# A change to a kernel

A Trainium2 kernel in raw Bass. Each change is traced through the code before it is run; then its result is given, and at the end why.

## The inputs

From the reference program:

~~~python
kernel_name = 'mk_adj_resnorm_d4_adj_r2_64a9f6'
~~~

The reference program's inputs, by name, type and shape:

~~~text
x: float32 [64, 128, 128]
adj: int32 [64, 128, 128]
nodemask: float32 [64, 128]
L0_gnn_W_fwd: float32 [128, 128]
L0_gnn_W_bwd: float32 [128, 128]
L0_gnn_W_loop: float32 [128, 128]
L0_gnn_Wg_fwd: float32 [128, 128]
L0_gnn_Wg_bwd: float32 [128, 128]
L0_gnn_Wg_loop: float32 [128, 128]
L0_gnn_b_fwd: float32 [39, 128]
L0_gnn_b_bwd: float32 [39, 128]
L0_gnn_b_loop: float32 [1, 128]
L0_gnn_bg_fwd: float32 [39, 128]
L0_gnn_bg_bwd: float32 [39, 128]
L0_gnn_bg_loop: float32 [1, 128]
L1_gnn_W: float32 [128, 128]
L1_gnn_a_1: float32 [128, 1]
L1_gnn_a_2: float32 [128, 1]
L1_gnn_a_12: float32 [128, 128]
L1_gnn_W_1: float32 [128, 128]
L1_gnn_W_2: float32 [128, 128]
L2_gnn_Wq: float32 [128, 128]
L2_gnn_bq: float32 [128]
L2_gnn_Wk: float32 [128, 128]
L2_gnn_bk: float32 [128]
L2_gnn_Wv: float32 [128, 128]
L2_gnn_bv: float32 [128]
L2_gnn_Wo: float32 [128, 128]
L2_gnn_bo: float32 [128]
L3_gnn_W: float32 [128, 128]
L3_gnn_a: float32 [32]
~~~

## The kernel

This version passes the check below. Parts that the changes do not touch are left out, as marked.

~~~python
from contextlib import ExitStack
import concourse.bass as bass
from concourse import mybir
F32 = mybir.dt.float32
BF16 = mybir.dt.bfloat16
I32 = mybir.dt.int32
ALU = mybir.AluOpType
ACT = mybir.ActivationFunctionType
AX = mybir.AxisListType
GRAPHS, N, D = 64, 128, 128
LAYERS = 4
G = 4
BATCHES = GRAPHS // G
W = G * D
HEADS = 8
HD = D // HEADS
HP = 32
HQ = 4
ALPHA = 0.2
EPS = 1e-5
MASKED = -1e30
LOWEST = -3e38
REL_LAST = 40
RELS = REL_LAST - 1
def need(eng, sem, value):
    if not isinstance(value, int) or value > 0:
        eng.wait_ge(sem, value)
def need_or(eng, sem, value, before, count):
    if isinstance(value, int) and value <= 0:
        eng.wait_ge(before, count)
    else:
        eng.wait_ge(sem, value)
AHEAD, BEHIND = 4, 14
LAP, EARLY = 6, 1
def graph(t):
    return 0 <= t < GRAPHS
def real(b):
    return not isinstance(b, int) or 0 <= b < BATCHES
def every_batch(eng, body, before=False, after=0):
    for b in range(-1 if before else 0, BATCHES + after):
        body(b, b % 2, b // 2)
def later_layers(layer1, layer2, layer3):
    for t in range(BATCHES + 1):
        layer1(t)
    for t in range(-4, 0):
        layer2(t)
    for t in range(3):
        layer1(BATCHES + 1 + t)
        layer2(t)
    two_layers(layer2, layer3)
def two_layers(layer2, layer3):
    for t in range(3, GRAPHS):
        layer2(t)
    for t in range(GRAPHS + BEHIND):
        layer2(GRAPHS + t)
        layer3(t)
def build(nc, t, out):
    ctx = ExitStack()
    with ctx:
        def sb(name, shape, dt=F32):
            return ctx.enter_context(nc.sbuf_tensor(name, shape, dt))
        sems = {}
        def sem(name):
            if name not in sems:
                sems[name] = ctx.enter_context(nc.semaphore(name))
            return sems[name]
        quad = ctx.enter_context(nc.psum_tensor("quad", [128, 2048], F32))
        pair = [quad[:, i * 1024:i * 1024 + 1024] for i in range(2)]
        pair += [ctx.enter_context(nc.psum_tensor(f"pair{i}", [128, 1024], F32))[:] for i in range(2, 4)]
        bank = [pair[i // 2][:, i % 2 * 512:i % 2 * 512 + 512] for i in range(8)]
        def cols(i, n=D):
            return slice(i * n, i * n + n)
        identf = sb("identf", [128, 128])
        identb = sb("identb", [128, 128], BF16)
        center = sb("center", [128, 128])
        headmask = sb("headmask", [128, HEADS])
        sel1 = sb("sel1", [128, HEADS * 128], BF16)
        sel2 = sb("sel2", [128, HEADS * 128], BF16)
        neghalf = sb("neghalf", [128, G])
        NAT = ["L0_gnn_W_loop", "L0_gnn_Wg_loop", "L1_gnn_W", "L1_gnn_a_12", "L2_gnn_Wq", "L2_gnn_Wk",
               "L2_gnn_Wv", "L2_gnn_Wo", "L3_gnn_W", "L0_gnn_W_fwd", "L0_gnn_Wg_fwd", "L0_gnn_W_bwd",
               "L0_gnn_Wg_bwd"]
        nat_all = sb("nat_all", [128, len(NAT) * 128])
        nat = {n: nat_all[:, cols(i)] for i, n in enumerate(NAT)}
        hg_w = {k: sb(f"hg_w_{k}", [128, 2 * D]) for k in ("loop", "fwd", "bwd")}
        hg_bias = sb("hg_bias", [128, 2 * D])
        bias_rest = sb("bias_rest", [128, 2 * D])
        bias_part = sb("bias_part", [128, 2 * D], BF16)
        bias3 = sb("bias3", [128, 4 * D], BF16)
        ones = sb("ones", [128, 128], BF16)
        minus_one = sb("minus_one", [128, 1])
        act_warm = sb("act_warm", [128, 1])
        a_cols = sb("a_cols", [128, 2])
        qk_bias = sb("qk_bias", [128, 4])
        evenodd = sb("evenodd", [128, 2])
        bk2 = sb("bk2", [128, 2])
        bvo = sb("bvo", [128, D])
        bo2 = sb("bo2", [128, D])
        bo_row = sb("bo_row", [128, D])
        a3_row = sb("a3_row", [128, 2 * HD])
        w12 = sb("w12", [128, 2 * D])
        w12c = sb("w12c", [128, 2 * D])
        w1T = sb("w1T", [128, 128])
        a12T = sb("a12T", [128, 128])
        a12w = sb("a12w", [128, 128])
        bil = sb("bil", [128, 128])
        wa1 = sb("wa1", [128, 128])
        gT = {k: sb(f"gT_{k}", [128, 128]) for k in ("loop", "fwd", "bwd")}
        qT_w = sb("qT_w", [128, 128])
        kT_w = sb("kT_w", [128, 128])
        vT_w = sb("vT_w", [128, 128])
        oT_w = sb("oT_w", [128, 128])
        a3_prod = sb("a3_prod", [128, 2 * D])
        a3_sum = sb("a3_sum", [128, 2 * HEADS])
        wh_w = sb("wh_w", [128, D + 2 * HEADS])
        X = sb("X", [128, GRAPHS * D])
        mask1 = sb("mask1", [128, GRAPHS * N], BF16)
        mask2 = sb("mask2", [128, GRAPHS * N], BF16)
        top = sb("top", [128, BATCHES])
        topmost = sb("topmost", [128, 1])
        toprow = sb("toprow", [1, 1])
        flag = sb("flag", [1, 1], I32)
        gx = sb("gx", [128, D])[:]
        xg = sb("xg", [128, D])
        xT = [sb(f"xT{s}", [128, W]) for s in range(2)]
        yb = [sb(f"yb{s}", [128, W]) for s in range(4)]
        bn = [sb(f"bn{s}", [128, G * 6]) for s in range(2)]
        mv = [sb(f"mv{s}", [128, G * 2]) for s in range(2)]
        rstd = [sb(f"rstd{s}", [128, G]) for s in range(2)]
        loopm = [sb(f"loopm{s}", [128, W]) for s in range(2)]
        hg = [sb(f"hg{s}", [128, 2 * W]) for s in range(2)]
        vals = [sb(f"vals{s}", [128, W]) for s in range(2)]
        work = [sb(f"work{s}", [128, 2 * W]) for s in range(2)]
        uT = [hg[s][:, 0:W] for s in range(2)]
        y2 = [hg[s][:, W:2 * W] for s in range(2)]
        small_t = vals
        lk = [work[s][:, 0:W] for s in range(2)]
        e1 = loopm
        pT1 = [work[s][:, W:2 * W] for s in range(2)]
        elu = [sb(f"elu{s}", [128, W]) for s in range(2)]
        xw1 = [sb(f"xw1{s}", [128, W]) for s in range(2)]
        z1 = [sb(f"z1{s}", [128, W]) for s in range(2)]
        nm1 = [sb(f"nm1{s}", [128, G]) for s in range(2)]
        den1 = [sb(f"den1{s}", [128, G]) for s in range(2)]
        rd1 = [sb(f"rd1{s}", [128, G]) for s in range(2)]
        y2x = [sb(f"y2x{s}", [128, G * (D + 1)]) for s in range(2)]
        qT = [uT[s] for s in range(2)]
        arena = sb("arena", [128, 16 * W])
        adj = arena[:].bitcast(I32)
        P2 = [arena[:, cols(i, 2 * W)] for i in range(3)]
        pT2 = [arena[:, cols(3 + i, 2 * W)] for i in range(2)]
        kk = [arena[:, cols(5 + i, 2 * W)] for i in range(2)]
        on = [arena[:, cols(14 + i, W)] for i in range(2)]
        onT = y2[0]
        RING3 = [work[0][:], work[1][:], P2[1], P2[2], P2[0]]
        t3 = kk
        vx = [sb(f"vx{s}", [128, G * HEADS * HP]) for s in range(2)]
        nmx2 = [sb(f"nmx2{i}", [128, HEADS]) for i in range(2)]
        rd3 = [sb(f"rd3{i}", [128, HEADS]) for i in range(2)]
        oT = [sb(f"oT{i}", [128, 2 * N]) for i in range(2)]
        eT = [sb(f"eT{s}", [128, W], BF16) for s in range(2)]
        ep = sb("ep", [128, G * 128], BF16)
        block = ctx.enter_context(nc.Block())
        def v3(ap, a):
            return ap.rearrange("p (a c) -> p a c", a=a)
        def x_of(b):
            return X[:, bass.ts(b, W)]
        def adj_of(b):
            return adj[:, bass.ts(b, W)]
        def heads_of(mask, b, g):
            return mask[:, bass.ts(G * b + g, N)].unsqueeze(1).broadcast_to([128, HQ, N])
        def terms_of(b):
            return mask1[:, bass.ts(b % 2, (G - 1) * HEADS * N)]
        def y_of(L, b):
            return yb[(b + 2) % 4 if L == 3 else b % 2]
        def z_of(g, n):
            return bank[6 + g // 2][:, g % 2 * (D + 1):g % 2 * (D + 1) + n]
        def first_k(b):
            return bank[1] if b < 0 else bank[7]
        def first_q(b):
            return bank[5] if b < 0 else bank[7]
        def rows_of(t):
            return RING3[t % 5]
        def pv_bank(g):
            return bank[6] if g < GRAPHS - 1 else bank[4]
        def proj(t):
            return bank[0] if t < 0 else bank[6]
        def out_bank(b):
            return bank[5] if b == BATCHES - 2 else bank[6]
        prep = []
        def add(dst, lhsT, rhs=None, after=-1):
            prep.append((dst, lhsT, rhs, after))
            return len(prep) - 1
# ... lines 194 to 216 left out
        def prep_bank(i):
            return bank[(1, 2, 6, 7)[i % 4]]
        def prep_copies(eng, copy, steps):
            for i in steps:
                dst = prep[i][0]
                eng.wait_ge(sem("prep_mm"), i + 1)
                copy(dst, prep_bank(i)[:, 0:dst.shape[-1]]).then_inc(sem("prep"), 1)
        def prep_pe(pe, steps):
            for i in steps:
                dst, lhsT, rhs, after = prep[i]
                need(pe, sem("prep"), max(after + 1, i - 3))
                o = prep_bank(i)[:, 0:dst.shape[-1]]
                if rhs is None:
                    last = nc.tensor.transpose(o, lhsT, identf[:])
                else:
                    last = nc.tensor.matmul(o, lhsT, rhs, start=True, stop=True)
                last.then_inc(sem("prep_mm"), 1)
            pe.wait_ge(sem("prep"), steps[-1] + 1)
# ... lines 235 to 240 left out
        rel = sb("rel", [128, 1])
        gmv, gbn, gln = mv[0][:, 0:2], bn[0][:, 0:6], vals[0][:, 2 * D:2 * D + 3]
        STEPS = GRAPHS * (RELS + 1)
        def read_flag(eng):
            eng.wait_ge(sem("flag_set"), 1)
            return eng.value_load(flag[0:1, 0:1], min_val=0, max_val=1)
        def if_general(eng, value, body):
            with eng.If(value > 0):
                eng.wait_ge(sem("L0_norm_done"), BATCHES)
                body(eng)
                eng.wait_ge(sem("G_again"), 16 * BATCHES)
        def general_steps(eng, step, bias=None):
            step(0, 0, True, 0)
            with eng.Fori(1, GRAPHS) as g:
                step(g, g, True, 0)
            with eng.Fori(0, RELS) as r:
                if bias:
                    bias(r)
                with eng.Fori(0, GRAPHS) as g:
                    step(GRAPHS * (r + 1) + g, g, False, r)
        def general_sync(sp, value):
            def body(sp):
                def bias(r):
                    sp.wait_ge(sem("G_hg"), GRAPHS * (r + 1))
                    for i, n in enumerate(("b_fwd", "bg_fwd", "b_bwd", "bg_bwd")):
                        src = t[f"L0_gnn_{n}"][bass.ds(r, 1), :].rearrange("a d -> (a d)").partition_broadcast(128)
                        sp.dma_start(gbias[:, cols(i)], src).then_inc(sem("G_bias"), 16)
                def load(i, g, loop, r):
                    need(sp, sem("G_sum"), i)
                    sp.dma_start(gx, t["x"][bass.ds(g, 1)].rearrange("g n d -> (g n) d")).then_inc(sem("G_x"), 16)
                    sp.dma_start(ga, t["adj"][bass.ds(g, 1)].rearrange("g n d -> (g n) d")).then_inc(sem("G_adj"), 16)
                general_steps(sp, load, bias)
                def again(g):
                    sp.wait_ge(sem("G_sum"), STEPS)
                    need(sp, sem("G_y"), g)
                    sp.dma_start(gx, t["x"][bass.ds(g, 1)].rearrange("g n d -> (g n) d")).then_inc(sem("G_x"), 16)
                    sp.wait_ge(sem("G_norm"), g + 1)
                    sp.dma_start(X[:, bass.ts(g, D)], xg[:]).then_inc(sem("G_kept"), 16)
# ... lines 279 to 285 left out
        def find_flag(dve):
            dve.wait_ge(sem("top_mm"), 1)
            nc.vector.tensor_reduce(toprow[:], bank[0][0:1, 0:128], AX.X, ALU.max).then_inc(sem("top_set"), 1)
            dve.wait_ge(sem("top_set"), 2)
            nc.vector.tensor_scalar(flag[:], toprow[:], 1.0, None, ALU.is_ge).then_inc(sem("flag_set"), 1)
        def general_dve(dve, value):
            def body(dve):
# ... lines 293 to 295 left out
                def bias(r):
                    dve.wait_ge(sem("G_onehot"), GRAPHS * (r + 1))
                    dve.wait_ge(sem("G_bias"), 64 * (r + 1))
                    nc.vector.tensor_scalar(rel[:], rel[:], 1.0, None, ALU.add).then_inc(sem("G_rel"), 1)
                def step(i, g, loop, r):
                    dve.wait_ge(sem("G_adj"), 16 * (i + 1))
# ... lines 302 to 304 left out
                    if not loop:
                        dve.wait_ge(sem("G_rel"), r + 3)
                        nc.vector.tensor_scalar(onehot[:, 0:N], bank[1][:, 0:N], rel[:], None, ALU.is_equal)
                    nc.vector.tensor_scalar(onehot[:, N:2 * N], gaf, rel[:], None, ALU.is_equal).then_inc(sem("G_onehot"), 1)
                    dve.wait_ge(sem("G_hg_mm"), i + 1)
                    if loop:
# ... lines 311 to 325 left out
                def norm(g):
# ... lines 327 to 331 left out
                    dve.wait_ge(sem("G_y"), g + 1)
                    nc.vector.bn_stats(gbn, yb[0][:, 0:D])
                    dve.drain()
                    nc.vector.bn_aggr(gmv, gbn)
                    dve.drain()
                    nc.vector.tensor_scalar(gln[:, 0:1], gmv[:, 0:1], -1.0, None, ALU.mult)
                    nc.vector.tensor_scalar(gln[:, 1:2], gmv[:, 1:2], EPS, None, ALU.add).then_inc(sem("G_stats"), 1)
                norm(0)
                with dve.Fori(1, GRAPHS) as g:
                    norm(g)
            if_general(dve, value, body)
        def masks_of_heads(dve):
            dve.wait_ge(sem("params"), sems["n_params"])
            dve.wait_ge(sem("pool_ready"), 1)
            nc.vector.tensor_reduce(evenodd[:], headmask[:].rearrange("p (a b) -> p b a", b=2), AX.X, ALU.add)\
              .then_inc(sem("kmask_set"), 1)
            dve.wait_ge(sem("kmask_set"), 1)
            nc.vector.tensor_scalar(bk2[:], evenodd[:], qk_bias[:, 1:2], None, ALU.mult).then_inc(sem("kmask_set"), 1)
        def late_weights(dve):
            dve.wait_ge(sem("prep"), bvo_at + 1)
            nc.vector.tensor_tensor(bo2[:], bvo[:], bo_row[:], ALU.add).then_inc(sem("bo_set"), 1)
            for half in range(2):
                nc.vector.tensor_tensor(v3(a3_prod[:, cols(half)], HEADS), v3(nat["L3_gnn_W"], HEADS),
                                        a3_row[:, cols(half, HD)].unsqueeze(1).broadcast_to([128, HEADS, HD]), ALU.mult)\
                  .then_inc(sem("dve_set"), 1)
            nc.vector.tensor_copy(wh_w[:, 0:D], nat["L3_gnn_W"])
            dve.wait_ge(sem("dve_set"), 5)
            nc.vector.tensor_reduce(a3_sum[:], v3(a3_prod[:], 2 * HEADS), AX.X, ALU.add).then_inc(sem("dve_set"), 1)
            dve.wait_ge(sem("dve_set"), 6)
            nc.vector.tensor_copy(wh_w[:, D:D + HEADS], a3_sum[:, HEADS:2 * HEADS])
            nc.vector.tensor_copy(wh_w[:, D + HEADS:], a3_sum[:, 0:HEADS])
        def general_act(act, value):
            def body(act):
                prep_copies(act, nc.scalar.copy, range(usual, len(prep)))
                def step(i, g, loop, r):
                    act.wait_ge(sem("G_hg"), i + 1)
                    gate = v3(ghg, 4)[:, 1:(2 if loop else 4):2, :]
                    nc.scalar.activation(gate, gate, ACT.Sigmoid).then_inc(sem("G_gate"), 1)
                general_steps(act, step)
            if_general(act, value, body)
        def general_pe(pe, value):
            def body(pe):
                prep_pe(pe, range(usual, len(prep)))
                def step(i, g, loop, r):
                    mm = nc.tensor.matmul
                    pe.wait_ge(sem("G_x"), 16 * (i + 1))
                    pe.wait_ge(sem("G_adjf"), i + 1)
                    nc.tensor.transpose(bank[0][:, 0:128], gx, identf[:])
                    nc.tensor.transpose(bank[1][:, 0:128], gaf, identf[:]).then_inc(sem("G_T_mm"), 1)
                    pe.wait_ge(sem("G_onehot"), i + 1)
                    if loop:
                        mm(bank[2][:, 0:2 * D], gxT, hg_w["loop"][:], start=True, stop=True).then_inc(sem("G_hg_mm"), 1)
                    else:
                        mm(bank[2][:, 0:2 * D], gxT, hg_w["fwd"][:], start=True, stop=True)
                        mm(bank[2][:, 2 * D:4 * D], gxT, hg_w["bwd"][:], start=True, stop=True).then_inc(sem("G_hg_mm"), 1)
                    pe.wait_ge(sem("G_vals"), i + 1)
                    if loop:
                        mm(bank[3][:, 0:D], onehot[:, N:2 * N], gvals[:, 0:D], start=True, stop=True).then_inc(sem("G_z_mm"), 1)
                    else:
                        mm(bank[3][:, 0:D], onehot[:, 0:N], gvals[:, 0:D], start=True, stop=False)
                        mm(bank[3][:, 0:D], onehot[:, N:2 * N], gvals[:, D:2 * D], start=False, stop=True).then_inc(sem("G_z_mm"), 1)
                general_steps(pe, step)
            if_general(pe, value, body)
        def general_pool(pool, value):
            def body(pool):
                def norm(g):
                    need(pool, sem("G_kept"), 16 * g)
                    pool.wait_ge(sem("G_stats"), g + 1)
                    nc.gpsimd.tensor_tensor(gln[:, 2:3], gln[:, 1:2], neghalf[:, 0:1], ALU.pow)
                    pool.drain()
                    nc.gpsimd.tensor_scalar(xg[:], yb[0][:, 0:D], gln[:, 0:1], gln[:, 2:3], ALU.add, ALU.mult)\
                      .then_inc(sem("G_norm"), 1)
                norm(0)
                with pool.Fori(1, GRAPHS) as g:
                    norm(g)
            if_general(pool, value, body)
        @block.sync
        def _(sp):
            for b in range(BATCHES):
                sp.dma_start(v3(x_of(b), G), t["x"][bass.ts(b, G)].rearrange("g n d -> n g d"))\
                  .then_inc(sem(f"x_loaded{b}"), 16)
                sp.dma_start(v3(adj_of(b), G), t["adj"][bass.ts(b, G)].rearrange("g n m -> n g m"))\
                  .then_inc(sem(f"adj_loaded{b}"), 16)
            general_sync(sp, read_flag(sp))
            sp.wait_ge(sem("pool_ready"), 1)
            sp.wait_ge(sem("L1_logits_mm"), BATCHES)
            for i in range(2 * (G - 1)):
                sp.dma_start(mask1[:, bass.ts(i, HEADS * N)], sel1[:]).then_inc(sem("L3_terms"), 16)
            sp.wait_ge(sem("L3_terms"), 32 * (G - 1))
            def terms(b):
                sp.wait_ge(sem("L3_eT"), b + 1)
                need(sp, sem("L3_s_mm"), G * (b - 1))
                for h in range(HEADS):
                    to = terms_of(b)[2 * HEADS + h:2 * HEADS + h + 65:32, :].rearrange("p (g c) -> p g c", g=G - 1)
                    sp.dma_start(to[:, :, cols(h)], eT[b % 2][h:h + 65:32, D:].rearrange("p (g c) -> p g c", g=G - 1))                      .then_inc(sem("L3_terms"), 16)
            for b in range(4):
                terms(b)
            for b in range(BATCHES):
                if real(b + 4):
                    terms(b + 4)
                sp.wait_ge(sem("L3_norm_done"), b + 1)
                sp.dma_start(out[bass.ts(b, G)].rearrange("g n d -> n g d"), v3(x_of(b), G)).then_inc(sem("stored"), 16)
            sp.wait_ge(sem("stored"), 16 * BATCHES)
        def norm_pow(pool, L, b, s, turn):
            pool.wait_ge(sem(f"L{L}_stats_done"), b + 1)
            nc.gpsimd.tensor_scalar(rstd[s][:], v3(mv[s][:], G)[:, :, 1], EPS, None, ALU.add)
            pool.drain()
            nc.gpsimd.tensor_tensor(rstd[s][:], rstd[s][:], neghalf[:], ALU.pow)
            pool.drain()
        def norm_scale(L, b, s, graphs):
            for g in graphs:
                last = nc.gpsimd.tensor_scalar(x_of(b)[:, cols(g)], y_of(L, b)[:, cols(g)], mv[s][:, 2 * g:2 * g + 1],
                                               rstd[s][:, g:g + 1], ALU.subtract, ALU.mult)
            if g == G - 1:
                last.then_inc(sem(f"L{L}_norm_done"), 1)
        def norm_pool(pool, L, b, s, turn):
            norm_pow(pool, L, b, s, turn)
            norm_scale(L, b, s, range(G))
        def y_slot_free(dve, L, b):
            if L == 3:
                if b in (2, 3):
                    dve.wait_ge(sem("L2_norm_done"), BATCHES - 3 + b)
                need(dve, sem("L3_norm_done"), b - 3)
            elif b < 2:
                if L > 0:
                    dve.wait_ge(sem(f"L{L - 1}_norm_done"), BATCHES - 1 + b)
            else:
                dve.wait_ge(sem(f"L{L}_norm_done"), b - 1)
        def stats_nodes(dve, L, b, s, graphs):
            dve.wait_ge(sem(f"L{L}_y_done"), b + 1)
            for g in graphs:
                nc.vector.bn_stats(bn[s][:, cols(g, 6)], y_of(L, b)[:, cols(g)])
        def stats_done(dve, L, s):
            dve.drain()
            for g in range(G):
                last = nc.vector.bn_aggr(mv[s][:, cols(g, 2)], bn[s][:, cols(g, 6)])
            last.then_inc(sem(f"L{L}_stats_done"), 1)
        def stats_dve(dve, L, b, s):
            stats_nodes(dve, L, b, s, range(G))
            stats_done(dve, L, s)
        @block.gpsimd
        def _(pool):
            nc.gpsimd.memset(bias_rest[:], 0.0)
            nc.gpsimd.memset(minus_one[:], -1.0)
            nc.gpsimd.memset(identf[:], 0.0).then_inc(sem("pool_set"), 1)
            steps = 1
            pool.wait_ge(sem("pool_set"), steps)
            def select(out_, pattern, base, op=ALU.not_equal, fill=1.0, step=1):
                nonlocal steps
                nc.gpsimd.affine_select(out=out_, in_=out_, compare_op=op, fill=fill, base=base,
                                        pattern=pattern, channel_multiplier=step).then_inc(sem("pool_set"), 1)
                steps += 1
                pool.wait_ge(sem("pool_set"), steps)
            select(identf[:], [[-1, 128]], 0)
            nc.gpsimd.memset(ones[:], 1.0)
            nc.gpsimd.tensor_copy(identb[:], identf[:]).then_inc(sem("ident"), 1)
            nc.gpsimd.memset(neghalf[:], -0.5)
            for s in range(2):
                nc.gpsimd.memset(v3(y2x[s][:], G)[:, :, D:D + 1], 1.0)
            nc.gpsimd.memset(center[:], 0.0)
            nc.gpsimd.memset(headmask[:], 1.0)
            nc.gpsimd.memset(sel1[:], 0.0)
            nc.gpsimd.memset(sel2[:], 0.0).then_inc(sem("pool_set"), 1)
            steps += 1
            pool.wait_ge(sem("pool_set"), steps)
            select(headmask[:], [[-HD, HEADS]], 0, ALU.is_ge, 0.0)
            select(headmask[:], [[HD, HEADS]], HD - 1, ALU.is_ge, 0.0, -1)
            for part in range(3):
                select(sel2[:].rearrange("p (h c) -> p h c", h=HEADS), [[-1, HEADS], [0, 128]], -32 * part)
                select(sel1[:].rearrange("p (h c) -> p h c", h=HEADS), [[-1, HEADS], [0, 128]], -32 * part - HEADS)
            select(center[:], [[0, 128]], 1 - D, fill=-1.0)
            select(center[:], [[-1, 128]], 0)
            select(center[:], [[1, 128]], 2 - 2 * D, fill=0.0)
            nc.gpsimd.memset(ep[:], 0.0).then_inc(sem("pool_set"), 1)
            pool.wait_ge(sem("pool_set"), steps + 1)
            nc.gpsimd.memset(ep[:].rearrange("p (g q c) -> p g q c", g=G, q=4)[:, :, 0:3, 2 * HEADS:3 * HEADS], 1.0)\
              .then_inc(sem("pool_ready"), 1)
            def layer0(b, s, turn):
                if b == BATCHES - 1:
                    value.append(read_flag(pool))
                norm_pool(pool, 0, b, s, turn)
            value = []
            every_batch(pool, layer0)
            general_pool(pool, value[0])
            def layer1(t):
                b = t - 4
                if real(b):
                    norm_pow(pool, 1, b, b % 2, b // 2)
                b = t - 1
                if real(b):
                    p = v3(lk[b % 2], G)
                    pool.wait_ge(sem("L1_max"), b + 1)
                    nc.gpsimd.tensor_tensor(p, p, nm1[b % 2][:].unsqueeze(2).broadcast_to([128, G, N]), ALU.add)\
                      .then_inc(sem("L1_less_max"), 1)
                b = t - 3
                if real(b):
                    pool.wait_ge(sem("L1_elu"), b + 1)
                    nc.gpsimd.tensor_tensor(yb[b % 2][:], elu[b % 2][:], x_of(b), ALU.add)\
                      .then_inc(sem("L1_y_done"), 1)
                b = t - 4
                if real(b):
                    norm_scale(1, b, b % 2, range(G))
            def layer2(t):
                if graph(t):
                    pool.wait_ge(sem("L2_max"), t + 1)
                    nc.gpsimd.tensor_tensor(v3(P2[t % 3], HEADS), v3(P2[t % 3], HEADS),
                                            nmx2[t % 2][:].unsqueeze(2).broadcast_to([128, HEADS, N]), ALU.add)\
                      .then_inc(sem("L2_less_max"), 1)
                b, j = t // G, t % G
                if j == 2 and real(b):
                    if b == 0:
                        pool.wait_ge(sem("bo_set"), 1)
                    pool.wait_ge(sem("L2_xT_mm"), b + 1)
                    x = v3(x_of(b), G)
                    nc.gpsimd.tensor_tensor(x, x, bo2[:].unsqueeze(1).broadcast_to([128, G, D]), ALU.add)\
                      .then_inc(sem("L2_x_bo"), 1)
                b, j = t // G - 3, t % G
                if j == 3 and real(b):
                    norm_pow(pool, 2, b, b % 2, b // 2)
                    norm_scale(2, b, b % 2, (0, 1))
                if j == 0 and real(b - 1):
                    norm_scale(2, b - 1, (b - 1) % 2, (2, 3))
            def layer3(t):
                if graph(t - 1):
                    pool.wait_ge(sem("L3_max"), t)
                    p = rows_of(t - 1)
                    nc.gpsimd.tensor_tensor(v3(p, HEADS), v3(p, HEADS),
                                            nmx2[(t - 1) % 2][:].unsqueeze(2).broadcast_to([128, HEADS, N]), ALU.subtract)\
                      .then_inc(sem("L3_less_max"), 1)
                b, j = t // G, t % G
                if j == 0 and real(b - 2):
                    pool.wait_ge(sem("L3_on"), G * (b - 1))
                    y = y_of(3, b - 2)
                    nc.gpsimd.tensor_tensor(y[:], y[:], x_of(b - 2), ALU.add).then_inc(sem("L3_y_done"), 1)
                if j == 3 and real(b - 2):
                    norm_pow(pool, 3, b - 2, b % 2, b // 2)
                    norm_scale(3, b - 2, b % 2, (0, 1))
                if j == 0 and real(b - 3):
                    norm_scale(3, b - 3, (b - 3) % 2, (2, 3))
            later_layers(layer1, layer2, layer3)
        @block.scalar
        def _(act):
            def row(ap, n):
                return ap.rearrange("a n -> (a n)").partition_broadcast(128) if len(ap.shape) == 2 else ap.partition_broadcast(128)
            def col(ap):
                return ap.rearrange("n a -> n a") if len(ap.shape) == 2 else ap.unsqueeze(1)
            act.dma_start(nat["L0_gnn_W_loop"], t["L0_gnn_W_loop"][:, :]).then_inc(sem("L0_params"), 16)
            act.dma_start(nat["L0_gnn_Wg_loop"], t["L0_gnn_Wg_loop"][:, :]).then_inc(sem("L0_params"), 16)
            act.wait_ge(sem("pool_set"), 1)
            for part in range(3):
                at = slice(32 * part, 32 * part + 1)
                for half, n in enumerate(("b_loop", "bg_loop")):
                    act.dma_start(bias_rest[at, cols(half)], t[f"L0_gnn_{n}"][:, :]).then_inc(sem("bias_loaded"), 16)
            nc.scalar.activation(act_warm[:], minus_one[:], ACT.Sigmoid)
            loads = [(nat[n], t[n][:, :]) for n in NAT[2:]]
            loads += [(a_cols[:, 0:1], col(t["L1_gnn_a_1"])), (a_cols[:, 1:2], col(t["L1_gnn_a_2"])),
                      (w12[:, 0:D], t["L1_gnn_W_1"][:, :]), (w12[:, D:2 * D], t["L1_gnn_W_2"][:, :]),
                      (qk_bias[:, 0:1], col(t["L2_gnn_bq"])), (qk_bias[:, 1:2], col(t["L2_gnn_bk"])),
                      (qk_bias[:, 3:4], col(t["L2_gnn_bv"])), (bo_row[:], row(t["L2_gnn_bo"], D)),
                      (a3_row[:], row(t["L3_gnn_a"], 2 * HD)),
                      (hg_bias[:, 0:D], row(t["L0_gnn_b_loop"], D)), (hg_bias[:, D:2 * D], row(t["L0_gnn_bg_loop"], D))]
            sems["n_params"] = 16 * len(loads)
            prep_copies(act, nc.scalar.copy, range(first))
# ... lines 595 to 663 left out
                    for i in range(2):
                        nc.scalar.copy(v3(y2x[s][:], G)[:, 2 * i:2 * i + 2, 0:D], v3(bank[3 + 2 * i], 2)[:, :, cols(1)])
                    for i in range(2):
                        last = nc.scalar.activation(v3(xw1[s][:, cols(i, 2 * D)], 2), v3(bank[3 + 2 * i], 2)[:, :, cols(0)],
                                                    ACT.Identity, bias=minus_one[:])
                    last.then_inc(sem("L1_xw"), 1)
            def slope(t):
                if graph(t):
                    act.wait_ge(sem("L3_s_mm"), t + 1)
                    need(act, sem("L3_max"), t - 1)
                    nc.scalar.activation(t3[t % 2], pair[t % 2], ACT.Relu, scale=ALPHA - 1.0).then_inc(sem("L3_scaled"), 1)
            def layer2(t):
                b, j = t // G, t % G
                if GRAPHS <= t < GRAPHS + EARLY:
                    slope(t - GRAPHS)
                if j == 1 and real(b + 1):
                    act.wait_ge(sem("L2_xT_mm"), b + 2)
                    need(act, sem("L2_v_mm"), b)
                    nc.scalar.copy(xT[(b + 1) % 2][:], proj(t - 1)).then_inc(sem("L2_xT"), 1)
                if t in (GRAPHS - 3, GRAPHS + 1):
                    first = t - GRAPHS + 3 >> 2
                    act.wait_ge(sem("L3_xT_mm"), first + 1)
                    nc.scalar.copy(xT[first][:], bank[6]).then_inc(sem("L3_xT"), 1)
                if t == GRAPHS - 1:
                    act.wait_ge(sem("L3_eT_mm"), 1)
                    nc.scalar.copy(eT[0][:], bank[7].bitcast(BF16)[:, 0:W]).then_inc(sem("L3_eT"), 1)
                if t == GRAPHS:
                    act.wait_ge(sem("L3_v_mm"), 1)
                    act.wait_ge(sem("L2_pv_mm"), GRAPHS - G)
                    nc.scalar.copy(vx[0][:].rearrange("p (a c) -> p a c", c=HP)[:, :, 0:HD],
                                   v3(bank[7], G * HEADS)).then_inc(sem("L3_v"), 1)
                if j == 1 and real(b):
                    act.wait_ge(sem("L2_v_mm"), b + 1)
                    need(act, sem("L2_pv_mm"), G * (b - 1))
                    nc.scalar.copy(vx[b % 2][:].rearrange("p (a c) -> p a c", c=HP)[:, :, 0:HD],
                                   v3(bank[7], G * HEADS)).then_inc(sem("L2_v"), 1)
                if j == 2 and real(b + 1):
                    act.wait_ge(sem("L2_k_mm"), b + 2)
                    need(act, sem("L2_s_mm"), G * b)
                    if b == -1:
                        act.wait_ge(sem("kmask_set"), 2)
                        act.wait_ge(sem("mask2_made"), BATCHES)
                    k = kk[(b + 1) % 2].rearrange("p (g e n) -> p e g n", g=G, e=2)
                    for e in range(2):
                        last = nc.scalar.activation(k[:, e], v3(first_k(b), G), ACT.Identity, bias=bk2[:, e:e + 1],
                                                    scale=evenodd[:, e:e + 1])
                    last.then_inc(sem("L2_k"), 1)
                if j == 3 and real(b + 1):
                    act.wait_ge(sem("L2_q_mm"), b + 2)
                    need(act, sem("L2_s_mm"), G * b)
                    nc.scalar.activation(qT[(b + 1) % 2], first_q(b), ACT.Identity, bias=qk_bias[:, 2:3],
                                         scale=HD ** -0.5).then_inc(sem("L2_q"), 1)
                if graph(t - 3):
                    act.wait_ge(sem("L2_pv_mm"), t - 2)
                    need(act, sem("L2_out_mm"), t - 4)
                    nc.scalar.copy(oT[(t - 3) % 2][:], pv_bank(t - 3)[:, 0:2 * N]).then_inc(sem("L2_oT"), 1)
                if graph(t - 1):
                    act.wait_ge(sem("L2_less_max"), t)
                    p = P2[(t - 1) % 3]
                    nc.scalar.activation(p, p, ACT.Exp).then_inc(sem("L2_exp"), 1)
                if graph(t - 2):
                    act.wait_ge(sem("L2_pT_mm"), t - 1)
                    need(act, sem("L2_pv_mm"), t - 3)
                    nc.scalar.copy(pT2[t % 2], pair[2]).then_inc(sem("L2_pT"), 1)
            def layer3(t):
                g = t - 5
                if graph(g):
                    act.wait_ge(sem("L3_pT_mm"), g + 1)
                    need(act, sem("L3_pv_mm"), g - 1)
                    nc.scalar.copy(pT2[g % 2], pair[2]).then_inc(sem("L3_pT"), 1)
                b, k = (t + AHEAD - 1) // G, (t + AHEAD - 1) % G
                if real(b) and b > 0:
                    if k == 0 and b > 1:
                        act.wait_ge(sem("L3_xT_mm"), b + 1)
                        need(act, sem("L3_v_mm"), b - 1)
                        nc.scalar.copy(xT[b % 2][:], bank[6]).then_inc(sem("L3_xT"), 1)
                if t >= EARLY:
                    slope(t)
                if graph(g):
                    act.wait_ge(sem("L3_pv_mm"), g + 1)
                    need(act, sem("L3_out_mm"), g - 1)
                    nc.scalar.copy(oT[g % 2][:], bank[7][:, 0:2 * N]).then_inc(sem("L3_oT"), 1)
                if k == 3 and real(b) and b > 0:
                    act.wait_ge(sem("L3_v_mm"), b + 1)
                    need(act, sem("L3_pv_mm"), G * (b - 1))
                    nc.scalar.copy(vx[b % 2][:].rearrange("p (a c) -> p a c", c=HP)[:, :, 0:HD],
                                   v3(bank[6], G * HEADS)).then_inc(sem("L3_v"), 1)
                if graph(t - 3):
                    act.wait_ge(sem("L3_less_max"), t - 2)
                    p = rows_of(t - 3)
                    nc.scalar.activation(p, p, ACT.Exp).then_inc(sem("L3_exp"), 1)
            later_layers(layer1, layer2, layer3)
        def split_e(dve, b, o):
            e = v3(o[:, 0:G * 2 * HEADS], G)
            dve.wait_ge(sem("L3_e_mm"), b + 1)
            need(dve, sem("L3_eT_mm"), b)
            for part in range(3):
                at = v3(ep[:], G)[:, :, 32 * part:32 * part + 2 * HEADS]
                need(dve, sem("L3_split"), 5 * b + 2 * part)
                nc.vector.tensor_copy(at, e).then_inc(sem("L3_split"), 1)
                if part < 2:
                    dve.wait_ge(sem("L3_split"), 5 * b + 2 * part + 1)
                    nc.vector.tensor_tensor(e, e, at, ALU.subtract).then_inc(sem("L3_split"), 1)
        @block.vector
        def _(dve):
            nc.vector.memset(bias3[:], 0.0).then_inc(sem("dve_set"), 1)
            dve.wait_ge(sem("dve_set"), 1)
            dve.wait_ge(sem("bias_loaded"), 96)
            for part in range(3):
                row = slice(32 * part, 32 * part + 1)
                nc.vector.tensor_copy(bias_part[:], bias_rest[:]).then_inc(sem("bias_split"), 1)
                dve.wait_ge(sem("bias_split"), 2 * part + 1)
                last = nc.vector.tensor_copy(v3(bias3[row, :], 2), bias_part[row, :].unsqueeze(1).broadcast_to([1, 2, 2 * D]))
                if part < 2:
                    last = nc.vector.tensor_tensor(bias_rest[:], bias_rest[:], bias_part[:], ALU.subtract)
                last.then_inc(sem("bias_split"), 1)
                if part < 2:
                    dve.wait_ge(sem("bias_split"), 2 * part + 2)
            for s in range(2):
                nc.vector.memset(vx[s][:], 0.0).then_inc(sem("dve_set"), 1)
            dve.wait_ge(sem("dve_set"), 3)
            for s in range(2):
                nc.vector.memset(vx[s][:].rearrange("p (a c) -> p a c", c=HP)[:, :, HD:HD + 1], 1.0)
            def layer0(b, s, turn):
                if real(b):
                    dve.wait_ge(sem(f"adj_loaded{b}"), 16)
                    need(dve, sem("L0_z_mm"), b - 1)
                    nc.vector.tensor_scalar(loopm[s][:], adj_of(b), 1.0, None, ALU.is_equal)
                    nc.vector.tensor_scalar(mask1[:, bass.ts(b, W)], adj_of(b), 0.0, MASKED, ALU.is_le, ALU.mult)
                    if b == BATCHES - 1:
                        dve.wait_ge(sem("L0_top"), BATCHES)
                        nc.vector.tensor_reduce(topmost[:], top[:], AX.X, ALU.max).then_inc(sem("top_set"), 1)
                    dve.wait_ge(sem("L0_gate"), b + 1)
                    for i in range(2):
                        last = nc.vector.tensor_tensor(v3(vals[s][:, cols(i, 2 * D)], 2), v3(bank[1 + 3 * s + i], 4)[:, 0:4:2, :],
                                                       v3(hg[s][:, cols(i, 2 * D)], 2), ALU.mult)
                    last.then_inc(sem("L0_vals"), 1)
                if real(b - 1):
                    dve.wait_ge(sem("L0_z_mm"), b)
                    y_slot_free(dve, 0, b - 1)
                    nc.vector.scalar_tensor_tensor(yb[1 - s][:], bank[3], 0.0, x_of(b - 1), ALU.max, ALU.add)\
                      .then_inc(sem("L0_y_done"), 1)
                    if b == BATCHES - 1:
                        find_flag(dve)
                    stats_dve(dve, 0, b - 1, 1 - s)
                if b == BATCHES - 1:
                    dve.wait_ge(sem("L0_hg_mm"), BATCHES)
                    for i in range(2):
                        nc.vector.memset(xT[i][96:128, :], 1.0).then_inc(sem("ones_row"), 1)
            every_batch(dve, layer0, after=1)
            general_dve(dve, read_flag(dve))
            masks_of_heads(dve)
            def layer1(t):
                if t == 1:
                    late_weights(dve)
                if real(t):
                    nc.vector.tensor_scalar(mask2[:, bass.ts(t, W)], adj_of(t), 0.0, MASKED, ALU.is_equal, ALU.mult)\
                      .then_inc(sem("mask2_made"), 1)
                b = t - 4
                if real(b):
                    stats_dve(dve, 1, b, b % 2)
                b = t - 1
                if real(b):
                    s = b % 2
                    dve.wait_ge(sem("L1_scaled"), b + 1)
                    need(dve, sem("L1_exp"), b - 1)
                    nc.vector.tensor_tensor(lk[s], bank[2], small_t[s][:], ALU.max).then_inc(sem("L1_leaky"), 1)
                    dve.wait_ge(sem("L1_leaky"), b + 1)
                    nc.vector.tensor_reduce(nm1[s][:], v3(lk[s], G), AX.X, ALU.max, negate=True).then_inc(sem("L1_max"), 1)
                b = t - 3
                if real(b):
                    s = b % 2
                    dve.wait_ge(sem("L1_elu_exp"), b + 1)
                    nc.vector.scalar_tensor_tensor(elu[s][:], z1[s][:], -1.0, elu[s][:], ALU.max, ALU.add)\
                      .then_inc(sem("L1_elu"), 1)
                b = t - 2
                if real(b):
                    s = b % 2
                    dve.wait_ge(sem("L1_z_mm"), b + 1)
                    nc.vector.reciprocal(rd1[s][:].rearrange("p (i g) -> p i g", i=2), v3(pair[3], 2)[:, :, D:2 * D + 2:D + 1])\
                      .then_inc(sem("L1_rden"), 1)
                    dve.wait_ge(sem("L1_rden"), b + 1)
                    for g in range(G):
                        last = nc.vector.scalar_tensor_tensor(z1[s][:, cols(g)], z_of(g, D), rd1[s][:, g:g + 1],
                                                              xw1[s][:, cols(g)], ALU.mult, ALU.add)
                    last.then_inc(sem("L1_z"), 1)
            def leaky_max(t):
                if graph(t):
                    p = rows_of(t)
                    if 2 <= t <= 4:
                        dve.wait_ge(sem("L2_pT_mm"), GRAPHS - 4 + t)
                    if t <= 1:
                        dve.wait_ge(sem("L2_less_max"), GRAPHS - 1 + t)
                    dve.wait_ge(sem("L3_scaled"), t + 1)
                    need(dve, sem("L3_pT_mm"), t - 4)
                    need(dve, sem("L3_less_max"), t - 1)
                    for h in range(HEADS):
                        last = nc.vector.tensor_tensor_reduce(p[:, cols(h)], pair[t % 2][:, cols(h)], t3[t % 2][:, cols(h)],
                                                              1.0, LOWEST, ALU.add, ALU.max, nmx2[t % 2][:, h:h + 1])
                    last.then_inc(sem("L3_max"), 1)
            def layer2(t):
                b, j = t // G, t % G
                if GRAPHS <= t < GRAPHS + EARLY:
                    leaky_max(t - GRAPHS)
                if t == GRAPHS + 2:
                    split_e(dve, 1, bank[6])
                if graph(t):
                    p = P2[t % 3].rearrange("p (s e n) -> p s e n", s=4, e=2)
                    s = quad[:].rearrange("p (s e n) -> p s e n", s=4, e=4)[:, :, 0:2]
                    dve.wait_ge(sem("L2_s_mm"), t + 1)
                    need(dve, sem("L2_pT_mm"), t - 2)
# ... lines 875 to 944 left out
            def transposes(dst, src, n):
                for i in range(n):
                    last = nc.tensor.transpose(dst[:, cols(i)], src[:, cols(i)], identf[:])
                return last
# ... lines 949 to 1039 left out
            def logit_terms(b, o):
                for i in range(G):
                    last = mm(o[:, cols(i, 2 * HEADS)], xT[b % 2][:, cols(i)], wh_w[:, D:], start=True, stop=True)
                last.then_inc(sem("L3_e_mm"), 1)
            def terms_back(b, o):
                pe.wait_ge(sem("L3_split"), 5 * (b + 1))
                for i in range(G):
                    last = nc.tensor.transpose(o.bitcast(BF16)[:, cols(i)], ep[:, cols(i)], identb[:])
                last.then_inc(sem("L3_eT_mm"), 1)
            def values(b, o):
                for i in range(G):
                    last = mm(o[:, cols(i)], xT[b % 2][:, cols(i)], wh_w[:, 0:D], start=True, stop=True)
                last.then_inc(sem("L3_v_mm"), 1)
            def back(b):
                if b < BATCHES - 2:
                    need(pe, sem("L2_oT"), G * (b + 2))
                elif b == BATCHES - 2:
                    pe.wait_ge(sem("L2_pT"), GRAPHS)
                else:
                    pe.wait_ge(sem("L3_v"), 2)
                pe.wait_ge(sem("L2_on"), G * (b + 1))
                transposes(out_bank(b), on[b % 2], G).then_inc(sem("L2_onT_mm"), 1)
            def project_out(b):
                pe.wait_ge(sem("L2_onT"), b + 1)
                for g in range(G):
                    last = mm(out_bank(b)[:, cols(g)], onT[:, cols(g)], oT_w[:], start=True, stop=True)
                last.then_inc(sem("L2_o_mm"), 1)
# ... lines 1067 to 1223 left out
def kernel(**inputs):
# ... lines 1225 to 1229 left out
    for name, value in inputs.items():
        a = np.ascontiguousarray(value)
        arrays[f"in_{name}"] = a
        handles[name] = nc.dram_tensor(f"in_{name}", a.shape, mybir.dt.from_np(a.dtype), kind="ExternalInput").ap()
    out = nc.dram_tensor("out", (GRAPHS, N, D), F32, kind="ExternalOutput").ap()
# ... lines 1235 to 1238 left out
~~~

## The check

Each version is built for the chip and then run in the instruction-level simulator with its race detector on. The run must end, and the outputs must be finite and agree with the reference within bounds. A version can fail by a data race, a semaphore race, a deadlock, NaN or inf, wrong values, a read of memory that it has not written, or a refusal by the build. The simulator fills memory that was never written with NaN and refuses most reads of bytes that still belong to an earlier tile.

## Change 1, to the kernel above

~~~diff
--- before.py
+++ after.py
@@ -77,6 +77,7 @@
         sel1 = sb("sel1", [128, HEADS * 128], BF16)
         sel2 = sb("sel2", [128, HEADS * 128], BF16)
         neghalf = sb("neghalf", [128, G])
+        eps4 = sb("eps4", [128, G])
         NAT = ["L0_gnn_W_loop", "L0_gnn_Wg_loop", "L1_gnn_W", "L1_gnn_a_12", "L2_gnn_Wq", "L2_gnn_Wk",
                "L2_gnn_Wv", "L2_gnn_Wo", "L3_gnn_W", "L0_gnn_W_fwd", "L0_gnn_Wg_fwd", "L0_gnn_W_bwd",
                "L0_gnn_Wg_bwd"]
@@ -434,8 +435,6 @@
             sp.wait_ge(sem("stored"), 16 * BATCHES)
         def norm_pow(pool, L, b, s, turn):
             pool.wait_ge(sem(f"L{L}_stats_done"), b + 1)
-            nc.gpsimd.tensor_scalar(rstd[s][:], v3(mv[s][:], G)[:, :, 1], EPS, None, ALU.add)
-            pool.drain()
             nc.gpsimd.tensor_tensor(rstd[s][:], rstd[s][:], neghalf[:], ALU.pow)
             pool.drain()
         def norm_scale(L, b, s, graphs):
@@ -464,8 +463,10 @@
         def stats_done(dve, L, s):
             dve.drain()
             for g in range(G):
-                last = nc.vector.bn_aggr(mv[s][:, cols(g, 2)], bn[s][:, cols(g, 6)])
-            last.then_inc(sem(f"L{L}_stats_done"), 1)
+                nc.vector.bn_aggr(mv[s][:, cols(g, 2)], bn[s][:, cols(g, 6)])
+            dve.drain()
+            m = v3(mv[s][:], G)
+            nc.vector.tensor_tensor(rstd[s][:], m[:, :, 1], eps4[:], ALU.add).then_inc(sem(f"L{L}_stats_done"), 1)
         def stats_dve(dve, L, b, s):
             stats_nodes(dve, L, b, s, range(G))
             stats_done(dve, L, s)
@@ -486,6 +487,7 @@
             nc.gpsimd.memset(ones[:], 1.0)
             nc.gpsimd.tensor_copy(identb[:], identf[:]).then_inc(sem("ident"), 1)
             nc.gpsimd.memset(neghalf[:], -0.5)
+            nc.gpsimd.memset(eps4[:], EPS)
             for s in range(2):
                 nc.gpsimd.memset(v3(y2x[s][:], G)[:, :, D:D + 1], 1.0)
             nc.gpsimd.memset(center[:], 0.0)
~~~

### Trace

1. Hunks.
   - `eps4 = sb("eps4", [128, G])` adds 16 bytes per partition.
   - `norm_pow` loses the Pool add of EPS into `rstd[s]` and one `pool.drain()`. Its wait on `L{L}_stats_done` stays.
   - `stats_done` moves the increment from the last `bn_aggr` to a new DVE `tensor_tensor`, which writes `rstd[s]` from `mv[s]` and `eps4`. A `dve.drain()` stands before it.
   - Pool setup gains `memset(eps4[:], EPS)` after the `neghalf` memset.

2. Space. The printed `sb` tensors add up to about 197,000 bytes per partition against about 208 KiB usable (212,992). The margin is far over 5 KiB, so 16 bytes do not matter.

3. Operands. `m = v3(mv[s][:], G)` is [128, 4, 2], so `m[:, :, 1]` is [128, 4] with step 2. `eps4` and `rstd[s]` are [128, 4]. All are F32 in SBUF and start at partition 0, so both inputs share a quadrant. An fp32 add is legal on DVE.

4. Is `mv` read stale by the new add? The four `bn_aggr` are followed by `dve.drain()`, and only then does the add read them. The Trainium skill's VectorE page warns that a same-engine read-after-write is unsafe with nothing between; here the explicit drain separates the two. Pool reads `mv` as well, and the increment on the add comes after that drain, so `bn_aggr` has finished. That closes the moved increment.

5. Does Pool find `rstd` ready? `pool.wait_ge(sem(f"L{L}_stats_done"), b + 1)` precedes the pow, the add carries the increment, and one drain remains between the pow and `norm_scale`. Each batch still gives one increment, 16 per layer.

6. Can DVE overwrite `rstd[s]` while Pool still scales with it?
   - L0, b=2: `y_slot_free` waits for `L0_norm_done` ≥ 1, so batch 0's scale is over. For b=15 it waits for 14, so batch 13 is over.
   - Layer change: b=0 waits for 15 of the previous layer (batch 14, slot 0), and b=1 waits for 16.
   - L1: Pool issues `L1_y_done` for batch b+2 at t=b+5, after `norm_scale(1, b, ...)` at t=b+4.
   - L3, b=0: `L3_y_done` comes at `layer3(8)`, after `layer2(72)`, which scales L2 batch 14's graphs 2 and 3. For b=1 it comes at `layer3(12)`, after `layer2(76)`, which finishes batch 15.
   - L3, later: `L3_y_done` of b comes at t=4(b+2), and the last scale of b-2 at t=4(b+1).
   Every `rstd` read sits in the instruction that reads `mv[s]`, so both buffers are released together.

7. Who orders `eps4` before its first DVE read? The writer is Pool's `nc.gpsimd.memset(eps4[:], EPS)`, which has no increment. It follows the `tensor_copy(identb...)` that increments `ident`, so `ident` does not cover it. The next increment behind it is `pool_set` on the `sel2` memset, and the last is `pool_ready`. The first reader is `stats_dve(dve, 0, 0, 0)`, in `layer0` at b=1.

8. The DVE waits before that read are `dve_set` (its own), `bias_loaded` 96, `bias_split`, `adj_loaded0/1`, `L0_gate`, `L0_z_mm` 1 and `L0_y_done` 1.
   - `bias_loaded` comes from ACT DMAs issued after `pool_set` ≥ 1, which is the `identf` memset and earlier than `eps4`.
   - `adj_loaded` comes from SP, which has waited for nothing from Pool.
   - `y_slot_free(dve, 0, 0)` waits for nothing, because b < 2 and L is 0. The first `L0_norm_done` wait comes for batch 2, after batch 0's statistics.
   - DVE's own `pool_ready` wait is in `masks_of_heads`, after all of layer 0.

9. Could PE or ACT carry the edge through `L0_z_mm` or `L0_gate`? PE's and ACT's layer 0 lines are left out. The visible needs are identity transposes, `ones` and the bias, and their Pool writes come no later than the `ident` increment. `center` and `sel1` belong to later weights and layers. No printed line supplies the edge; an unseen `pool_ready` wait in PE's start could.

10. Would the value be wrong? The memset comes early in Pool's setup, while the first statistics need loads, preparation and matmuls. In simulated time the write very probably lands first, so NaN is unlikely. A race detector asks for an ordering edge, and none is shown.

11. Other neighbours. The general path uses `gln` for its own EPS and does not touch `rstd` or `eps4`. No wait was removed with the Pool add.

12. Weighing. Shapes, drains, reuse of `rstd` and semaphore counts all hold. The open place is `eps4`: Pool writes it after `ident`, and DVE reads it in layer 0 before any printed wait on a later Pool increment. The forecast is a data race on `eps4` at the first layer 0 statistics, with a pass possible only if hidden PE or ACT lines wait for a later Pool increment, such as `pool_ready`, first.

Verdict before the run: it fails with a data race (chance of passing: 33 in 100).

### Result

The version failed with a data race.

~~~text
RaceCondition: Single-core race (core 0)
READ(eps4) without proper synchronization with prior op WRITE(eps4) which is Pool instruction #13, but this READ is only synchronized with Pool instructions through #11.
Prior Instruction I-410 :  PL Memset out=[dt.float32@eps4_set:[[4, 128], [1, 4]]] mode=Const constant=925353388 
Current Instruction I-3583 : DVE TensorTensor out=[dt.float32@rstd0_set:[[4, 128], [1, 4]]] in=[dt.float32@mv0_set+1:[[8, 128], [2, 4]], dt.float32@eps4_set:[[4, 128], [1, 4]]] op=AluOpType.add  update:S[L0_stats_done]++1
~~~

## Trying a fix

Steps 7 and 8 found it: `Memset` I-410, Pool #13, writes `eps4`; DVE add I-3583 is ordered only through Pool #11. Writing `eps4` before the `identf` memset puts it under `pool_set` 1, which reaches DVE through printed waits: ACT's, then `bias_loaded` 96.

~~~diff
--- before.py
+++ after.py
@@ -475,4 +475,5 @@
             nc.gpsimd.memset(bias_rest[:], 0.0)
             nc.gpsimd.memset(minus_one[:], -1.0)
+            nc.gpsimd.memset(eps4[:], EPS)
             nc.gpsimd.memset(identf[:], 0.0).then_inc(sem("pool_set"), 1)
             steps = 1
@@ -488,5 +489,4 @@
             nc.gpsimd.tensor_copy(identb[:], identf[:]).then_inc(sem("ident"), 1)
             nc.gpsimd.memset(neghalf[:], -0.5)
-            nc.gpsimd.memset(eps4[:], EPS)
             for s in range(2):
                 nc.gpsimd.memset(v3(y2x[s][:], G)[:, :, D:D + 1], 1.0)
~~~

The `eps4` write now precedes the increment that ACT awaits before the six bias loads, and DVE waits for all 96 counts before any statistics. No semaphore count, space total or wait changes. What remains is a second race that the first hid, on `rstd` or `mv`, most likely around layer 2, whose DVE lines are left out. Both buffers share their last Pool reader, so the old protection should hold and a pass is likely. Chance of passing: 91 in 100.

The patched version passed the check.

The run confirms that the new place orders `eps4` before DVE's add; the patched version was not run on a chip. The patch cures the fault, adds no wait and gives up nothing of the change. Placing the memset just before the `identb` copy would likely serve too, but rests on left-out lines. The forecast's "whose DVE lines are left out" is too wide: the start of DVE's `layer2` is printed.

## Why change 1 failed

The deciding rule, from the Trainium skill's architecture overview, is that engines are ordered only through semaphores, so an increment protects only writes at or before it. The kernel before the change had no such cross-engine read: EPS was an immediate of a Pool instruction, and `neghalf` is filled and read on Pool.

On a chip nothing holds DVE back either. A stale value is improbable but not excluded (not run).

The trace in hindsight. The forecast was right, and by the real cause. Steps 7 and 8 decided it.

Step 6 is false in "Every `rstd` read sits in the instruction that reads `mv[s]`": the pow in `norm_pow` reads `rstd[s]` and `neghalf` only. It precedes the scaling on Pool with a drain between, so the reuse argument survives. Its "Layer change" line is false for layer 1: DVE's `layer1` is printed whole and calls no `y_slot_free`. There the order comes from `L1_y_done`, which Pool issues after all of its layer 0 scaling. For L2 the call, if any, is in left-out lines, and for L3 `y_slot_free` takes another branch, which the trace's own L3 lines do not need.

Step 9 rested on left-out PE and ACT lines. The first result settles that doubt: no hidden wait covered the memset where the change put it. The patched version passed with no other wait added, so the run showed no second fault in the reuse of `rstd` or `mv`.

To carry over. When a constant tile is added to one engine's setup and read on another, find an increment on a compute instruction or a drain of the writing engine, at or after its write, that the reader waits for, directly or through another engine, before the first read; an increment just before the write does not count.
